# A change to a kernel

A Trainium2 kernel in Tile for eight cores. Each change is traced through the code before it is run; then its result is given, and at the end why.

## The reference

~~~python
import numpy as np
import jax
import jax.numpy as jnp
def _softmax(x, axis=-1):
    return jax.nn.softmax(x, axis=axis)
def _gelu(x):
    return jax.nn.gelu(x, approximate=True)
def _silu(x):
    return jax.nn.silu(x)
def _sigmoid(x):
    return jax.nn.sigmoid(x)
def _layernorm(x, axis=-1, eps=1e-05):
    m = jnp.mean(x, axis=axis, keepdims=True)
    v = jnp.var(x, axis=axis, keepdims=True)
    return (x - m) / jnp.sqrt(v + eps)
def _scatter_add(tgt, idx, src, axis=0):
    return tgt.at[idx].add(src)
def _segment_sum(src, seg, n):
    return jax.ops.segment_sum(src, seg, n)
kernel_name = 'mk_adaln_d1_jaxref_r8_ed8d82'
def setup_float32(seed: int=0):
    np.random.seed(seed)
    _w = jnp.asarray
    def _L0_attn_setup():
        import math
        import jax, jax.numpy as jnp
        import numpy as np
        B, T, E, H = (2, 256, 256, 16)
        D = E // H
        def _alibi_slopes(n):
            start = 2.0 ** (-2.0 ** (-(math.log2(n) - 3)))
            return np.array([start * start ** i for i in range(n)], dtype=np.float32)
        key = jax.random.key(0)
        ks = jax.random.split(key, 5)
        w_scale = 0.02
        return {'x': jax.random.normal(ks[0], (B, T, E), dtype=jnp.float32), 'Wq': jax.random.normal(ks[1], (E, E), dtype=jnp.float32) * w_scale, 'bq': jnp.zeros((E,), jnp.float32), 'Wk': jax.random.normal(ks[2], (E, E), dtype=jnp.float32) * w_scale, 'bk': jnp.zeros((E,), jnp.float32), 'Wv': jax.random.normal(ks[3], (E, E), dtype=jnp.float32) * w_scale, 'bv': jnp.zeros((E,), jnp.float32), 'Wo': jax.random.normal(ks[4], (E, E), dtype=jnp.float32) * w_scale, 'bo': jnp.zeros((E,), jnp.float32), 'slopes': jnp.asarray(_alibi_slopes(H))}
    _L0_attn_in = _L0_attn_setup()
    def _L0_ffn_setup():
        import jax, jax.numpy as jnp
        import numpy as np
        TOP_K = 4
        NUM_EXPERTS = 16
        key = jax.random.key(0)
        ks = jax.random.split(key, 6)
        B, S, H, I, E = (2, 128, 256, 224, NUM_EXPERTS)
        return {'x': jax.random.normal(ks[0], (B, S, H), dtype=jnp.float32), 'router_w': jax.random.normal(ks[1], (E, H), dtype=jnp.float32) * 0.02, 'expert_bias': jnp.zeros((E,), dtype=jnp.float32), 'gate_proj': jax.random.normal(ks[2], (E, H, I), dtype=jnp.float32) * 0.02, 'up_proj': jax.random.normal(ks[3], (E, H, I), dtype=jnp.float32) * 0.02, 'down_proj': jax.random.normal(ks[4], (E, I, H), dtype=jnp.float32) * 0.02}
    _L0_ffn_in = _L0_ffn_setup()
    _L0_c = _w((lambda *s: np.random.randn(*s).astype(np.float32) * 0.05)(1, 256))
    _L0_wmod = _w((lambda *s: np.random.randn(*s).astype(np.float32) * 0.05)(256, 6 * 256) * 256 ** (-0.5))
    _d = {'L0_attn_x': _L0_attn_in['x'], 'L0_attn_Wq': _L0_attn_in['Wq'], 'L0_attn_bq': _L0_attn_in['bq'], 'L0_attn_Wk': _L0_attn_in['Wk'], 'L0_attn_bk': _L0_attn_in['bk'], 'L0_attn_Wv': _L0_attn_in['Wv'], 'L0_attn_bv': _L0_attn_in['bv'], 'L0_attn_Wo': _L0_attn_in['Wo'], 'L0_attn_bo': _L0_attn_in['bo'], 'L0_attn_slopes': _L0_attn_in['slopes'], 'L0_ffn_router_w': _L0_ffn_in['router_w'], 'L0_ffn_expert_bias': _L0_ffn_in['expert_bias'], 'L0_ffn_gate_proj': _L0_ffn_in['gate_proj'], 'L0_ffn_up_proj': _L0_ffn_in['up_proj'], 'L0_ffn_down_proj': _L0_ffn_in['down_proj'], 'L0_c': _L0_c, 'L0_wmod': _L0_wmod}
    _x0 = _d['L0_attn_x']
    _d['L0_attn_x'] = jax.random.normal(jax.random.fold_in(jax.random.key(0), 1), (1, 1024, 256), dtype=_x0.dtype)
    del _x0
    return _d
def reference_float32(L0_attn_x, L0_attn_Wq, L0_attn_bq, L0_attn_Wk, L0_attn_bk, L0_attn_Wv, L0_attn_bv, L0_attn_Wo, L0_attn_bo, L0_attn_slopes, L0_ffn_router_w, L0_ffn_expert_bias, L0_ffn_gate_proj, L0_ffn_up_proj, L0_ffn_down_proj, L0_c, L0_wmod):
    def _L0_attn_ref(x, Wq, bq, Wk, bk, Wv, bv, Wo, bo, slopes):
        import math
        import jax, jax.numpy as jnp
        import numpy as np
        B, T, E, H = (2, 256, 256, 16)
        D = E // H
        def _alibi_slopes(n):
            start = 2.0 ** (-2.0 ** (-(math.log2(n) - 3)))
            return np.array([start * start ** i for i in range(n)], dtype=np.float32)
        b, t, e = x.shape
        h, d = (H, e // H)
        scaling = d ** (-0.5)
        q = (jnp.einsum('bte,fe->btf', x, Wq) + bq) * scaling
        k = jnp.einsum('bte,fe->btf', x, Wk) + bk
        v = jnp.einsum('bte,fe->btf', x, Wv) + bv
        q = q.reshape(b, t, h, d)
        k = k.reshape(b, t, h, d)
        v = v.reshape(b, t, h, d)
        scores = jnp.einsum('bihd,bjhd->bhij', q, k)
        pos = jnp.arange(t)
        alibi = -jnp.abs(pos[None, :] - pos[:, None]).astype(scores.dtype)
        scores = scores + slopes[:, None, None] * alibi
        probs = jax.nn.softmax(scores.astype(jnp.float32), axis=-1).astype(scores.dtype)
        out = jnp.einsum('bhij,bjhd->bihd', probs, v).reshape(b, t, e)
        return jnp.einsum('bte,fe->btf', out, Wo) + bo
    def _L0_ffn_ref(x, router_w, expert_bias, gate_proj, up_proj, down_proj):
        import jax, jax.numpy as jnp
        import numpy as np
        TOP_K = 4
        NUM_EXPERTS = 16
        logits = jnp.einsum('bsh,eh->bse', x, router_w) + expert_bias
        scores = jax.nn.softmax(logits, axis=-1)
        top_w, top_idx = jax.lax.top_k(scores, TOP_K)
        top_w = top_w / jnp.sum(top_w, axis=-1, keepdims=True)
        g = jnp.einsum('bsh,khe->bske', x, gate_proj)
        u = jnp.einsum('bsh,khe->bske', x, up_proj)
        act = jax.nn.silu(g) * u
        out = jnp.einsum('bske,keh->bskh', act, down_proj)
        sel = jnp.take_along_axis(out, top_idx[..., None], axis=2)
        return jnp.sum(sel * top_w[..., None], axis=2)
    x = L0_attn_x
    mod = (_silu(L0_c) @ L0_wmod).reshape(L0_c.shape[0], 6, 1, -1)
    sa, ca, ga, sb, cb, gb = (mod[:, 0], mod[:, 1], mod[:, 2], mod[:, 3], mod[:, 4], mod[:, 5])
    ga = (2 * (ga >= 0) - 1) * jnp.maximum(jnp.abs(ga), 0.25)
    gb = (2 * (gb >= 0) - 1) * jnp.maximum(jnp.abs(gb), 0.25)
    h = _layernorm(x, axis=-1) * (1 + ca) + sa
    x = x + ga * _L0_attn_ref(h, L0_attn_Wq, L0_attn_bq, L0_attn_Wk, L0_attn_bk, L0_attn_Wv, L0_attn_bv, L0_attn_Wo, L0_attn_bo, L0_attn_slopes)
    h = _layernorm(x, axis=-1) * (1 + cb) + sb
    x = x + gb * _L0_ffn_ref(h, L0_ffn_router_w, L0_ffn_expert_bias, L0_ffn_gate_proj, L0_ffn_up_proj, L0_ffn_down_proj)
    return x
_drawn_inputs = setup_float32
def setup_float32(seed=0):
    import zlib
    import numpy as np
    out = dict(_drawn_inputs(seed))
    spreads = {'L0_attn_bq': (0.0, 0.8),
     'L0_attn_bk': (0.0, 0.8),
     'L0_attn_bv': (0.0, 0.8),
     'L0_attn_bo': (0.0, 0.331),
     'L0_ffn_expert_bias': (0.0, 0.8)}
    factors = {'L0_attn_Wq': 8.0,
     'L0_attn_Wk': 8.0,
     'L0_attn_Wv': 8.0,
     'L0_attn_Wo': 6.051,
     'L0_attn_slopes': 8.0,
     'L0_ffn_router_w': 8.0,
     'L0_ffn_gate_proj': 8.0,
     'L0_ffn_up_proj': 8.0,
     'L0_ffn_down_proj': 8.0}
    for name, (base, spread) in spreads.items():
        noise = np.random.default_rng([zlib.crc32(name.encode()), seed]).standard_normal(out[name].shape)
        drawn = base * np.exp(spread * noise) if base else spread * noise
        out[name] = jnp.asarray(drawn.astype(out[name].dtype))
    for name, factor in factors.items():
        out[name] = (out[name] * factor).astype(out[name].dtype)
    return out
def setup_inputs():
    return {k: jnp.asarray(v).astype(jnp.bfloat16) for k, v in setup_float32(0).items()}
def reference(**inputs):
    out = reference_float32(**{k: v.astype(jnp.float32) for k, v in inputs.items()})
    return jax.tree.map(lambda v: v.astype(jnp.bfloat16), out)
~~~

## The kernel

This version passes the check below.

~~~python
import contextlib
import numpy as np
import concourse.bass as bass
from concourse import mybir
from concourse.replica_groups import get_cc_xor_peer_info
BF = mybir.dt.bfloat16
F32 = mybir.dt.float32
HF = mybir.dt.float16
ACT = mybir.ActivationFunctionType
ALU = mybir.AluOpType
SHIFT = 54.0
Z_LO, Z_HI = 1e-32, 1e34
def input_shard_spec():
    return {}
def _tables():
    p = np.arange(128)
    ident = np.eye(128, dtype=np.float32)
    above = -2.0 * np.maximum(p[None, :] - p[:, None], 0).astype(np.float32)
    d = p % 32
    gm = np.zeros((128, 128), np.float32)
    cs = np.zeros((128, 4), np.float32)
    for h in range(16):
        gm[h, (h % 4) * 32:(h % 4) * 32 + 32] = 1.0
        cs[h, h // 4] = 1.0
    sg = np.where((d >= 16) & (d <= 18), -1.0, 1.0)[:, None]
    cst = np.concatenate([ident, gm, cs, above, sg, sg], axis=1).astype(np.float16)
    mk = np.zeros((8, 128, 3, 128), np.float32)
    lo = np.arange(128, dtype=np.float32)
    for pid in range(8):
        for k in range(2):
            jb = pid ^ k
            s = 1.0 if jb <= pid else -1.0
            mk[pid, d < 16, k, :] = 1.0
            mk[pid, d == 16, k, :] = s
            mk[pid, d == 17, k, :] = s * jb * 128.0
            mk[pid, d == 18, k, :] = s * lo
            mk[pid, d == 19, k, :] = 1.0
        mk[pid, d < 16, 2, :] = 1.0
        mk[pid, d == 16, 2, :] = -4.0 * (128 * pid + lo)
        mk[pid, (d == 17) | (d == 18), 2, :] = 4.0
        mk[pid, d == 19, 2, :] = -4.0 * SHIFT
    return cst, mk.reshape(8 * 128, 384).astype(np.float16)
def kernel(tc, ins, outs):
    nc = tc.nc
    out = outs[0]
    V, S, G, T = nc.vector, nc.scalar, nc.gpsimd, nc.tensor
    x = ins["L0_attn_x"]
    cst_np, mk_np = _tables()
    cst_d = nc.inline_tensor(cst_np, name="cst_tab")
    mk_d = nc.inline_tensor(mk_np, name="mk_tab")
    es = contextlib.ExitStack()
    sb = es.enter_context(tc.sbuf_pool(name="sb", bufs=1))
    pp = es.enter_context(tc.psum_pool(name="pp", bufs=1))
    Sb = [pp.tile([128, 2, 512], F32, name=f"S{i}") for i in range(2)]
    Ob = [pp.tile([128, 512], F32, name=f"O{i}") for i in range(2)]
    Pj = [pp.tile([128, 512], F32, name=f"J{i}")[:] for i in range(2)]
    rot = {"j": 0, "s": 0, "p": 0}
    def nxt(key, lst):
        rot[key] += 1
        return lst[rot[key] % len(lst)]
    def st(shape, dt, name):
        return sb.tile(shape, dt, name=name)
    xt = [st([128, 256], BF, f"xt{k}") for k in range(2)]
    ccol = st([128, 2], BF, "ccol")
    wm = st([128, 2, 1536], BF, "wm")
    cst = st([128, 390], HF, "cst")
    mk = st([128, 384], HF, "mk")
    wqn = st([128, 2, 256], BF, "wqn")
    wkn = st([128, 2, 256], BF, "wkn")
    wvn = st([128, 2, 256], BF, "wvn")
    won = st([128, 2, 256], BF, "won")
    gk = st([16, 2, 32], BF, "gk")
    slbc = st([128, 16], BF, "slbc")
    ebbc = st([128, 16], BF, "ebbc")
    bvb = st([128, 2], BF, "bvb")
    bvc = st([128, 2], F32, "bvc")
    boc = st([128, 2], BF, "boc")
    rwn = st([16, 256], BF, "rwn")
    wgu = st([128, 4, 2, 2, 896], BF, "wgu")
    wdn = st([128, 4, 7, 256], BF, "wdn")
    junk = st([128, 512], HF, "junk")
    es.enter_context(tc.manual_schedule(engines={mybir.EngineType.PE, mybir.EngineType.Activation,
                                                 mybir.EngineType.DVE, mybir.EngineType.SP,
                                                 mybir.EngineType.Pool}))
    S.preload_act_table_set("natural_log_exp_and_others")
    V.memset(gk[:], 0.0)
    V.memset(gk[:, 0, 17:20], 1.0)
    V.memset(gk[:, 1, 16:20], 1.0)
    V.memset(junk[:], 0.0)
    WkT = st([128, 2, 16, 32], BF, "WkT")
    WqT = st([128, 2, 16, 32], BF, "WqT")
    QBD = st([128, 4, 4, 128], HF, "QBD")
    kv0 = st([128, 2, 784], HF, "kv0")
    kvr = [st([128, 784], HF, f"kv{k}") for k in range(1, 8)]
    eps = st([128, 1], F32, "eps")
    V.memset(eps[:], 1e-5)
    V.memset(WkT[:], 0.0)
    V.memset(WqT[:], 0.0)
    V.memset(kv0[:, :, 512:784].rearrange("p i (h d) -> p i h d", d=17)[:, :, :, 16:17], 1.0)
    V.memset(kvr[0][:, 512:784].rearrange("p (h d) -> p h d", d=17)[:, :, 16:17], 1.0)
    wm_d = ins["L0_wmod"][:, :].rearrange("(p k) f -> p k f", k=2)
    def wn(ap):
        return ap.rearrange("(m p) e -> p m e", p=128)
    nc.sync.dma_start(out=ccol[:], in_=ins["L0_c"][0, :].rearrange("(p k) -> p k", k=2))
    wm_d = ins["L0_wmod"][:, :].rearrange("(p k) f -> p k f", k=2)
    def wn(ap):
        return ap.rearrange("(m p) e -> p m e", p=128)
    nc.scalar.dma_start(out=cst[:], in_=cst_d[:, :])
    nc.scalar.dma_start(out=wkn[:], in_=wn(ins["L0_attn_Wk"][:, :]))
    nc.scalar.dma_start(out=wqn[:], in_=wn(ins["L0_attn_Wq"][:, :]))
    nc.scalar.dma_start(out=wvn[:], in_=wn(ins["L0_attn_Wv"][:, :]))
    nc.sync.dma_start(out=wm[:, :, 0:512], in_=wm_d[:, :, 0:512])
    pid_s = nc.sync.partition_id()
    def ldx(k):
        off = (pid_s if k == 0 else (pid_s + 9 - 2 * (pid_s % 2)) % 8) * 128
        nc.sync.dma_start(out=xt[k][:], in_=x[0, bass.ds(off, 128), :])
    ldx(0)
    nc.sync.dma_start(out=mk[:], in_=mk_d[bass.ds(pid_s * 128, 128), :])
    ldx(1)
    nc.sync.dma_start(out=wm[:, :, 512:1536], in_=wm_d[:, :, 512:1536])
    nc.sync.dma_start(out=won[:], in_=wn(ins["L0_attn_Wo"][:, :]))
    nc.sync.dma_start(out=rwn[:], in_=ins["L0_ffn_router_w"][:, :])
    with nc.allow_non_contiguous_dma("small bias vectors"):
        sl = ins["L0_attn_slopes"][:]
        G.dma_start(out=gk[:, 0, 16:17], in_=sl.rearrange("(h o) -> h o", o=1))
        G.dma_start(out=gk[:, 0, 0:16], in_=ins["L0_attn_bk"][:].rearrange("(h d) -> h d", d=16))
        G.dma_start(out=gk[:, 1, 0:16], in_=ins["L0_attn_bq"][:].rearrange("(h d) -> h d", d=16))
        G.dma_start(out=slbc[:], in_=sl.partition_broadcast(128))
    gp, up, dp = ins["L0_ffn_gate_proj"], ins["L0_ffn_up_proj"], ins["L0_ffn_down_proj"]
    dpf = dp[:, :, :].rearrange("e i h -> (e i) h").rearrange("(g p c) h -> p g c h", p=128, c=7)
    def load_gu(g, gu, k):
        nc.sync.dma_start(out=wgu[:, g, gu, k].rearrange("p (e i) -> p e i", i=224),
                          in_=(gp, up)[gu][4 * g:4 * g + 4].rearrange("e (p k) i -> k p e i", k=2)[k])
    load_gu(0, 0, 0)
    load_gu(0, 0, 1)
    ident = cst[:, 0:128]
    gmk = cst[0:16, 128:256]
    csl = cst[0:16, 256:260]
    above = cst[:, 260:388]
    sgn = cst[:, 388:389]
    mq = mk[:, 256:384]
    def warm(n, cols=512, bank=None):
        for _ in range(n):
            T.matmul((Sb[0][:, 0] if bank is None else bank)[:, 0:cols], lhsT=junk[:, 0:128], rhs=junk[:, 0:cols], start=True, stop=True)
    identb_t = st([128, 128], BF, "identb")
    mv = st([128, 2, 2], F32, "mv")
    rstd = st([128, 2], F32, "rstd")
    xh = [st([128, 256], HF, f"xh{k}") for k in range(2)]
    hT = [st([128, 2, 128], HF, f"hT{k}") for k in range(2)]
    Mq4 = st([128, 4, 128], HF, "Mq4")
    bst = [st([128, 6], F32, f"bst{i}") for i in range(2)]
    def ln_stats(k):
        V.bn_stats(out=bst[k][:], in_=xt[k][:])
        V.bn_aggr(out=mv[:, k], in_=bst[k][:])
    def ln_rstd(a, b):
        S.activation(out=rstd[:, a:b], in_=mv[:, a:b, 1], func=ACT.Ln, bias=eps[:])
        S.activation(out=rstd[:, a:b], in_=rstd[:, a:b], func=ACT.Exp, scale=-0.5)
    def ln_norm(k):
        V.tensor_scalar(out=xh[k][:], in0=xt[k][:], scalar1=mv[:, k, 0:1], scalar2=rstd[:, k:k + 1],
                        op0=ALU.subtract, op1=ALU.mult)
    ce = st([128, 2], F32, "ce")
    sc = st([128, 2], F32, "sc")
    shl = st([128, 2, 2], BF, "shl")
    mod = st([128, 12], F32, "mod")
    mhl = st([128, 12, 2], F32, "mhl")
    wmv = wm[:].rearrange("p k (s u) -> p k s u", u=256)
    def modpart(lo, hi):
        mp = nxt("j", Pj)[:, 0:24].rearrange("p (a b) -> p a b", b=2)
        for ch in range(lo, hi):
            s, h = ch // 2, ch % 2
            for k in range(2):
                if s in (3, 4):
                    lw = wmv[:, k, s].rearrange("p (q two) -> p two q", two=2)[:, h]
                else:
                    lw = wmv[:, k, s, h * 128:(h + 1) * 128]
                T.matmul(mp[:, ch, :], lhsT=lw, rhs=shl[:, k, :], start=(ch == lo and k == 0),
                         stop=(ch == hi - 1 and k == 1), skip_group_check=True)
        V.tensor_copy(out=mhl[:, lo:hi], in_=mp[:, lo:hi])
        V.tensor_tensor(out=mod[:, lo:hi], in0=mhl[:, lo:hi, 0], in1=mhl[:, lo:hi, 1], op=ALU.add)
    def wtrans(src, dt=BF, bank=None):
        ps = (nxt("j", Pj) if bank is None else bank).bitcast(dt)[:, 0:512].rearrange("p (k m f) -> p k m f", k=2, m=2)
        for kk in range(2):
            for m in range(2):
                T.transpose(ps[:, kk, m, :], src[:, m, kk * 128:(kk + 1) * 128],
                            identb_t[:] if dt == BF else ident)
        return ps
    def padview(ps):
        return ps.rearrange("p k m (h d) -> p k (m h) d", d=16)
    gl = st([16, 2, 4, 32], HF, "gl")
    acol = st([128, 2, 4], F32, "acol")
    def fr_trans(b):
        ps = nxt("j", Pj).bitcast(HF)[:, 0:256].rearrange("p (k t) -> p k t", k=2)
        for kk in range(2):
            T.transpose(ps[:, kk], xh[b][:, kk * 128:(kk + 1) * 128], ident)
        return ps
    def fr_mod(b, ps):
        for kk in range(2):
            V.tensor_scalar(out=hT[b][:, kk], in0=ps[:, kk], scalar1=mod[:, 2 + kk:3 + kk],
                            scalar2=mod[:, kk:kk + 1], op0=ALU.mult, op1=ALU.add)
    WkTf = WkT[:].rearrange("p k h d -> p k (h d)")
    WqTf = WqT[:].rearrange("p k h d -> p k (h d)")
    WvT = st([128, 2, 256], BF, "WvT")
    def KT(b):
        return (kv0[:, 0] if b == 0 else kvr[b - 1][:])[:, 0:512].rearrange("p (c t) -> p c t", c=4)
    def Va(b):
        return (kv0[:, 0] if b == 0 else kvr[b - 1][:])[:, 512:784].rearrange("p (h d) -> p h d", d=17)
    def fr_k_mm(b, half):
        ps = nxt("j", Pj)[:, 0:256].rearrange("p (a t) -> p a t", a=2)
        for c2 in range(2):
            cc = 2 * half + c2
            for kk in range(2):
                T.matmul(ps[:, c2], lhsT=WkTf[:, kk, cc * 128:(cc + 1) * 128], rhs=hT[b][:, kk],
                         start=(kk == 0), stop=(kk == 1))
        return ps
    def fr_k_ev(b, half, ps):
        for c2 in range(2):
            cc = 2 * half + c2
            V.scalar_tensor_tensor(out=KT(b)[:, cc], in0=mk[:, b * 128:(b + 1) * 128],
                                   scalar=acol[:, 0, cc:cc + 1], in1=ps[:, c2], op0=ALU.mult, op1=ALU.add)
    qps = [Ob[i][:, 0:256].rearrange("p (a t) -> p a t", a=2) for i in range(2)]
    def fr_q_mm(half):
        for cc in range(2 * half, 2 * half + 2):
            qp = qps[half][:, cc - 2 * half]
            T.matmul(qp, lhsT=ident, rhs=Mq4[:, cc], start=True, stop=False)
            for kk in range(2):
                T.matmul(qp, lhsT=WqTf[:, kk, cc * 128:(cc + 1) * 128], rhs=hT[0][:, kk],
                         start=False, stop=(kk == 1))
    def fr_q_ev(half, r, eng):
        h2_ = slice(2 * half, 2 * half + 2)
        rs = slice(32 * r, 32 * r + 32)
        if eng is V:
            V.tensor_scalar(out=QBD[rs, h2_, r], in0=qps[half][rs], scalar1=0.25, scalar2=None, op0=ALU.mult)
        else:
            S.activation(out=QBD[rs, h2_, r], in_=qps[half][rs], func=ACT.Copy, scale=0.25)
    def fr_v_mm(b, bank=None):
        ps = (nxt("j", Pj) if bank is None else bank)[:, 0:256]
        for kk in range(2):
            T.matmul(ps, lhsT=hT[b][:, kk], rhs=WvT[:, kk], start=(kk == 0), stop=(kk == 1))
        return ps.rearrange("p (h d) -> p h d", d=16)
    def fr_v_ev(b, src):
        if b == 0:
            for i in range(2):
                S.activation(out=kv0[:, i, 512:784].rearrange("p (h d) -> p h d", d=17)[:, :, 0:16], in_=src,
                             func=ACT.Copy)
        else:
            V.tensor_copy(out=Va(b)[:, :, 0:16], in_=src)
    slI = st([128, 4, 4, 128], HF, "slI")
    G.memset(QBD[:], 0.0)
    slv = slbc[:].rearrange("p (c r) -> p c r", r=4)
    for c in range(4):
        G.tensor_tensor(out=slI[:, c], in0=ident.unsqueeze(1).broadcast_to([128, 4, 128]),
                        in1=slv[:, c].unsqueeze(2).broadcast_to([128, 4, 128]), op=ALU.mult)
    with nc.allow_non_contiguous_dma("small bias vectors"):
        G.dma_start(out=bvb[:], in_=ins["L0_attn_bv"][:].rearrange("(k p) -> p k", p=128))
        G.dma_start(out=boc[:], in_=ins["L0_attn_bo"][:].rearrange("(k p) -> p k", p=128))
        G.dma_start(out=ebbc[:], in_=ins["L0_ffn_expert_bias"][:].partition_broadcast(128))
    land = st([128, 8, 256], BF, "land")
    warm(5)
    V.tensor_copy(out=identb_t[:], in_=ident)
    S.activation(out=ce[:], in_=ccol[:], func=ACT.Exp, scale=-1.0)
    psk = wtrans(wkn)
    S.activation(out=WkT[:, :, :, 0:16], in_=padview(psk), func=ACT.Copy)
    V.tensor_scalar(out=ce[:], in0=ce[:], scalar1=1.0, scalar2=None, op0=ALU.add)
    V.reciprocal(out=ce[:], in_=ce[:])
    V.tensor_tensor(out=sc[:], in0=ce[:], in1=ccol[:], op=ALU.mult)
    V.tensor_copy(out=shl[:, :, 0], in_=sc[:])
    V.tensor_tensor(out=shl[:, :, 1], in0=sc[:], in1=shl[:, :, 0], op=ALU.subtract)
    V.tensor_copy(out=gk[:, 1, 17:19], in_=gk[:, 0, 16:17].broadcast_to([16, 2]))
    for q in range(2):
        V.tensor_tensor(out=gl[:, q], in0=gk[:, q].unsqueeze(1).broadcast_to([16, 4, 32]),
                        in1=gmk.rearrange("p (r d) -> p r d", d=32), op=ALU.mult)
    warm(1)
    psq = wtrans(wqn, bank=Sb[1][:, 0])
    S.activation(out=WqT[:, :, :, 0:16], in_=padview(psq), func=ACT.Copy)
    psv = wtrans(wvn, bank=Ob[1][:])
    S.activation(out=WvT[:].rearrange("p k f -> p (k f)"), in_=psv.rearrange("p k m f -> p (k m f)"),
                 func=ACT.Copy)
    aps = nxt("j", Pj)[:, 0:8].rearrange("p (q c) -> p q c", q=2)
    for q in range(2):
        T.matmul(aps[:, q], lhsT=gl[:, q].rearrange("p r d -> p (r d)"), rhs=csl, start=(q == 0),
                 stop=(q == 1), skip_group_check=True)
    ln_stats(0)
    ln_rstd(0, 1)
    V.tensor_copy(out=acol[:], in_=aps)
    for cc in range(4):
        S.activation(out=Mq4[:, cc], in_=mq, func=ACT.Copy, scale=acol[:, 1, cc:cc + 1])
    warm(1)
    modpart(0, 4)
    V.tensor_scalar(out=mod[:, 2:4], in0=mod[:, 2:4], scalar1=1.0, scalar2=None, op0=ALU.add)
    ln_norm(0)
    warm(2)
    tp0 = fr_trans(0)
    fr_mod(0, tp0)
    ln_stats(1)
    ln_rstd(1, 2)
    ln_norm(1)
    warm(1)
    kp0 = fr_k_mm(0, 0)
    fr_q_mm(0)
    kp1 = fr_k_mm(0, 1)
    vp0 = fr_v_mm(0, Sb[1][:, 0])
    fr_q_mm(1)
    for r in range(4):
        fr_q_ev(0, r, S)
    fr_k_ev(0, 0, kp0)
    fr_k_ev(0, 1, kp1)
    V.tensor_scalar(out=kv0[:, 1, 0:512], in0=kv0[:, 0, 0:512], scalar1=sgn, scalar2=None, op0=ALU.mult)
    fr_v_ev(0, vp0)
    tp1 = fr_trans(1)
    for r in range(4):
        fr_q_ev(1, r, V)
    fr_mod(1, tp1)
    with tc.collective(replica_groups=[list(range(8))], shared_outs=[t[:] for t in kvr[1:]], sems=6) as cx:
        for arm in tc.SwitchCoreId([mybir.EngineType.Pool], n=128):
            rank = arm.logical % 8
            base = arm.logical - rank
            for k in range(2, 8):
                info = get_cc_xor_peer_info(base + rank, k, node_id_4=arm.node_id_4)
                cx.remote_dma(kvr[k - 1][:], kv0[:, 0 if rank < rank ^ k else 1], remote_sem=cx.sems[k - 2],
                              pid=info.peer_pid, routing_id=info.peer_routing_id,
                              dma_engine_mask=info.peer_dma_mask)
            for k in range(2, 8):
                back = get_cc_xor_peer_info(base + (rank ^ k), k, node_id_4=arm.node_id_4)
                cx.wait_inc(cx.sems[k - 2], bin(back.peer_dma_mask).count("1"), acquire=[kvr[k - 1][:]])
    G.memset(wgu[:, 0, 1, 0, 0:1], 0.0)
    G.memset(land[:], 0.0)
    for g in range(4):
        for gu in range(2):
            for k in range(2):
                if (g, gu) != (0, 0):
                    load_gu(g, gu, k)
        nc.sync.dma_start(out=wdn[:, g], in_=dpf[:, g])
    Pt = [st([128, 2, 4, 128], BF, f"P{i}") for i in range(4)]
    oh = [Ob[i][:, 0:136].rearrange("p (h d) -> p h d", d=17) for i in range(2)]
    def s_mm(b, hh):
        ps = nxt("s", Sb)
        for c2 in range(2):
            cc = 2 * hh + c2
            if b == 0:
                T.matmul(ps[:, c2], lhsT=above, rhs=slI[:, cc], start=True, stop=False)
            T.matmul(ps[:, c2], lhsT=KT(b)[:, cc], rhs=QBD[:, cc], start=(b != 0), stop=True)
        P = nxt("p", Pt)
        S.activation(out=P[:].rearrange("p a r q -> p a (r q)"), in_=ps[:], func=ACT.Exp)
        return P
    def pv_mm(b, hh, P, first, last):
        for c2 in range(2):
            for r in range(4):
                h = 4 * (2 * hh + c2) + r
                T.matmul(oh[hh][:, h % 8], lhsT=P[:, c2, r], rhs=Va(b)[:, h],
                         start=first and c2 == 0 and r == 0, stop=last and c2 == 1 and r == 3,
                         skip_group_check=True)
    def attention(order, work):
        slots = [(b, hh) for b in order for hh in range(2)]
        pend = []
        n = 0
        for i, (b, hh) in enumerate(slots):
            P = s_mm(b, hh)
            pend.append((b, hh, P))
            for f in work[i] if i < len(work) else []:
                f()
            if len(pend) > 1:
                pv_mm(*pend.pop(0), first=n < 2, last=n >= 14)
                n += 1
        half_norm(0)
        half_tr(0)
        pv_mm(*pend.pop(0), first=False, last=True)
        half_evac(0)
        half_wo(0)
        half_norm(1)
        half_tr(1)
        half_evac(1)
        half_wo(1)
    sg = st([128, 2, 2], F32, "sg")
    ga = st([128, 2, 2], F32, "ga")
    wos = st([128, 2, 256], HF, "wos")
    WoT = st([128, 2, 256], HF, "WoT")
    gab = st([128, 2, 2], BF, "gab")
    xres = st([128, 256], F32, "xres")
    gbb = st([128, 256], F32, "gbb")
    gbi = st([128, 256], F32, "gbi")
    gbs = st([128, 256], F32, "gbs")
    xg = st([128, 256], F32, "xg")
    xgh = st([128, 2, 256], BF, "xgh")
    rsm = st([128, 1], F32, "rsm")
    rwT = st([128, 2, 16], BF, "rwT")
    ebh = st([128, 16], F32, "ebh")
    def prep1():
        modpart(4, 12)
        V.tensor_scalar(out=mod[:, 8:10], in0=mod[:, 8:10], scalar1=1.0, scalar2=None, op0=ALU.add)
        gv = mod[:].rearrange("p (a s k) -> p a s k", a=2, s=3)[:, :, 2]
        V.tensor_scalar(out=sg[:], in0=gv, scalar1=0.0, scalar2=2.0, op0=ALU.is_ge, op1=ALU.mult)
        V.tensor_scalar(out=sg[:], in0=sg[:], scalar1=-1.0, scalar2=None, op0=ALU.add)
        V.tensor_tensor(out=ga[:], in0=gv, in1=sg[:], op=ALU.mult)
        V.scalar_tensor_tensor(out=ga[:], in0=ga[:], scalar=0.25, in1=sg[:], op0=ALU.max, op1=ALU.mult)
        for m in range(2):
            V.tensor_scalar(out=wos[:, m], in0=won[:, m], scalar1=ga[:, 0, m:m + 1], scalar2=None,
                            op0=ALU.mult)
        V.tensor_tensor(out=gab[:, 0], in0=ga[:, 0], in1=boc[:], op=ALU.mult)
        V.tensor_copy(out=gab[:, 1], in_=ga[:, 1])
        V.tensor_copy(out=bvc[:], in_=bvb[:])
        V.tensor_scalar(out=ebh[:], in0=ebbc[:], scalar1=0.5, scalar2=None, op0=ALU.mult)
    def prep2():
        ps = wtrans(wos, HF)
        V.tensor_copy(out=WoT[:].rearrange("p k f -> p (k f)"), in_=ps.rearrange("p k m f -> p (k m f)"))
    def prep3():
        bps = nxt("j", Pj).rearrange("p (q m f) -> p q m f", q=2, m=2)
        for q in range(2):
            for m in range(2):
                T.matmul(bps[:, q, m], lhsT=gab[:, q, m:m + 1].broadcast_to([128, 128]), rhs=ident,
                         start=True, stop=True)
        V.tensor_tensor(out=xres[:], in0=bps[:, 0].rearrange("p m f -> p (m f)"), in1=xt[0][:], op=ALU.add)
        V.tensor_copy(out=gbb[:], in_=bps[:, 1].rearrange("p m f -> p (m f)"))
        V.reciprocal(out=gbi[:], in_=gbb[:])
        rps = nxt("j", Pj).bitcast(BF)[:, 0:32].rearrange("p (k e) -> p k e", k=2)
        rwv = rwn[:].rearrange("e (p k) -> e k p", k=2)
        for k in range(2):
            T.transpose(rps[:, k], rwv[:, k], identb_t[0:16, 0:16])
        V.tensor_scalar(out=rwT[:], in0=rps, scalar1=0.5, scalar2=None, op0=ALU.mult)
    def nb_k(half):
        fr_k_ev(1, half, fr_k_mm(1, half))
    work = [[lambda: nb_k(0), lambda: nb_k(1)], [lambda: fr_v_ev(1, fr_v_mm(1))], [], [], [prep1], [], [prep2], [],
            [prep3]]
    rz = st([128, 16], F32, "rz")
    an = st([128, 16, 16], HF, "an")
    aT = st([128, 2, 128], HF, "aT")
    x2 = st([128, 256], F32, "x2")
    bs2 = st([128, 6], F32, "bs2")
    mv2 = st([128, 2], F32, "mv2")
    rs2 = st([128, 1], F32, "rs2")
    x2h = st([128, 2, 128], HF, "x2h")
    h2 = st([128, 2, 128], HF, "h2")
    lg = st([128, 16], F32, "lg")
    t8 = st([128, 8], F32, "t8")
    zr = st([128, 16], F32, "zr")
    th = st([128, 16], F32, "th")
    dn = st([128, 16], F32, "dn")
    ex = st([128, 16], F32, "ex")
    wt = st([128, 16], HF, "wt")
    sm = st([128, 1], F32, "sm")
    xps_l = []
    def half_norm(i):
        hs = slice(8 * i, 8 * i + 8)
        V.reciprocal(out=rz[:, hs], in_=oh[i][:, :, 16])
        V.tensor_tensor(out=an[:, hs], in0=oh[i][:, :, 0:16],
                        in1=rz[:, hs].unsqueeze(2).broadcast_to([128, 8, 16]), op=ALU.mult)
    tps = [Pj[0].bitcast(HF)[:, 0:128], Sb[1][:, 0].bitcast(HF)[:, 0:128]]
    def half_tr(i):
        hs = slice(8 * i, 8 * i + 8)
        T.transpose(tps[i], an[:, hs].rearrange("p h d -> p (h d)"), ident)
    def half_evac(i):
        V.tensor_scalar(out=aT[:, i], in0=tps[i], scalar1=bvc[:, i:i + 1], scalar2=None, op0=ALU.add)
    def half_wo(i):
        warm(1, 256)
        T.matmul(Pj[1][:, 0:256], lhsT=aT[:, i], rhs=WoT[:, i], start=(i == 0), stop=(i == 1))
    def chain():
        V.tensor_tensor(out=x2[:], in0=Pj[1][:, 0:256], in1=xres[:], op=ALU.add)
        V.bn_stats(out=bs2[:], in_=x2[:])
        V.bn_aggr(out=mv2[:], in_=bs2[:])
        S.activation(out=rs2[:], in_=mv2[:, 1:2], func=ACT.Ln, bias=eps[:])
        S.activation(out=rs2[:], in_=rs2[:], func=ACT.Exp, scale=-0.5)
        S.preload_act_table(ACT.Silu)
        x2v = x2[:].rearrange("p (q k) -> p k q", k=2)
        hps = [Pj[k].bitcast(HF)[:, 0:128] for k in range(2)]
        warm(5)
        for k in range(2):
            V.tensor_scalar(out=x2h[:, k], in0=x2v[:, k], scalar1=mv2[:, 0:1], scalar2=rs2[:], op0=ALU.subtract,
                            op1=ALU.mult)
            T.transpose(hps[k], x2h[:, k], ident)
        for k in range(2):
            V.tensor_scalar(out=h2[:, k], in0=hps[k], scalar1=mod[:, 8 + k:9 + k], scalar2=mod[:, 6 + k:7 + k],
                            op0=ALU.mult, op1=ALU.add)
    def router():
        warm(1)
        lps = Ob[1][:, 0:16]
        for k in range(2):
            T.matmul(lps, lhsT=h2[:, k], rhs=rwT[:, k], start=(k == 0), stop=(k == 1))
        V.tensor_tensor(out=lg[:], in0=lps, in1=ebh[:], op=ALU.add)
        V.max(out=t8[:], in_=lg[:])
        S.activation(out=th[:], in_=lg[:], func=ACT.Tanh, bias=t8[:, 0:1], scale=-1.0)
        V.memset(t8[:, 4:8], 3.0e38)
        V.match_replace(out=zr[:], in_to_replace=t8[:], in_values=lg[:], imm_value=-3.0e38)
        V.tensor_scalar(out=dn[:], in0=th[:], scalar1=1.0, scalar2=None, op0=ALU.add)
        V.reciprocal(out=dn[:], in_=dn[:])
        V.scalar_tensor_tensor(out=ex[:], in0=th[:], scalar=-1.0, in1=dn[:], op0=ALU.add, op1=ALU.mult)
        V.scalar_tensor_tensor(out=wt[:], in0=zr[:], scalar=-3.0e38, in1=ex[:], op0=ALU.is_equal,
                               op1=ALU.mult, accum_out=sm[:])
    act = [st([128, 4 - u % 2, 128], BF, f"act{u}") for u in range(8)]
    tmp = [st([128, 4, 128], BF, f"tmp{i}") for i in range(4)]
    silb = [st([128, 512], BF, f"sil{i}") for i in range(3)]
    wtx = st([128, 16, 32], HF, "wtx")
    wtb = st([128, 4, 128], HF, "wtb")
    fps = Ob[0][:, 0:256]
    flag_v = []
    def gu_mm(u, ps):
        for j in range(4 - u % 2):
            c = 4 * (u % 2) + j
            for gu in range(2):
                for k in range(2):
                    T.matmul(ps[gu][:, j * 128:(j + 1) * 128], lhsT=wgu[:, u // 2, gu, k, c::7], rhs=h2[:, k],
                             start=(k == 0), stop=(k == 1))
    def gu_act(u, ps):
        n = 128 * (4 - u % 2)
        S.activation(out=silb[u % 3][:, 0:n], in_=ps[0][:, 0:n], func=ACT.Silu)
        V.tensor_tensor(out=tmp[u % 4][:].rearrange("p m t -> p (m t)")[:, 0:n], in0=ps[1][:, 0:n],
                        in1=silb[u % 3][:, 0:n], op=ALU.mult)
    def wt_mm():
        wv = wtx[:].rearrange("p (g j) r -> p g (j r)", j=4)
        for g in range(4):
            T.matmul(Ob[1][:, g * 128:(g + 1) * 128], lhsT=wv[:, g], rhs=ident, start=True, stop=True)
        S.activation(out=wtb[:].rearrange("p g t -> p (g t)"), in_=Ob[1][:], func=ACT.Copy)
    def wt_mul(u):
        n = 4 - u % 2
        V.tensor_tensor(out=act[u][:], in0=tmp[u % 4][:, 0:n],
                        in1=wtb[:, u // 2].unsqueeze(1).broadcast_to([128, n, 128]), op=ALU.mult)
    def x2_scaled():
        V.reciprocal(out=rsm[:], in_=sm[:])
        V.scalar_tensor_tensor(out=xg[:], in0=x2[:], scalar=sm[:], in1=gbi[:], op0=ALU.mult, op1=ALU.mult)
        V.tensor_scalar(out=gbs[:], in0=gbb[:], scalar1=rsm[:], scalar2=None, op0=ALU.mult)
        V.tensor_copy(out=xgh[:, 0], in_=xg[:])
        V.tensor_tensor(out=xgh[:, 1], in0=xg[:], in1=xgh[:, 0], op=ALU.subtract)
    def x2_mm():
        for i in range(2):
            T.matmul(fps, lhsT=identb_t[:], rhs=xgh[:, i], start=(i == 0), stop=False)
    def down(u):
        for j in range(4 - u % 2):
            T.matmul(fps, lhsT=act[u][:, j], rhs=wdn[:, u // 2, 4 * (u % 2) + j], start=False,
                     stop=(u == 7 and j == 2))
    def ffn(first):
        sv = [[b[:, 0], b[:, 1]] for b in Sb] + [Pj]
        def gu(u):
            gu_mm(u, sv[u % 3])
            gu_act(u, sv[u % 3])
        gu_mm(0, sv[0])
        gu_mm(1, sv[1])
        gu_mm(2, sv[2])
        V.tensor_copy(out=wtx[:], in_=wt[:].unsqueeze(2).broadcast_to([128, 16, 32]))
        gu_act(0, sv[0])
        gu_act(1, sv[1])
        wt_mm()
        x2_scaled()
        gu_act(2, sv[2])
        if first:
            guard_mm()
            guard_flag()
        gu(3)
        wt_mul(0)
        wt_mul(1)
        gu(4)
        wt_mul(2)
        wt_mul(3)
        gu(5)
        x2_mm()
        down(0)
        down(1)
        wt_mul(4)
        wt_mul(5)
        gu(6)
        down(2)
        wt_mul(6)
        gu(7)
        wt_mul(7)
        if first:
            flag_v.append(nc.values_load(flag[0:1, 0:1], min_val=0, max_val=1))
        for u in range(3, 7):
            down(u)
        down(7)
    okg = st([128, 2, 16], BF, "okg")
    ones = st([128, 1], BF, "ones")
    cnt = st([1, 1], F32, "cnt")
    flag = st([1, 1], mybir.dt.int32, "flag")
    G.memset(ones[:], 1.0)
    def guard_rows():
        G.tensor_scalar(out=okg[:, 0], in0=rz[:], scalar1=1.0 / Z_HI, scalar2=None, op0=ALU.is_ge)
        G.tensor_scalar(out=okg[:, 1], in0=rz[:], scalar1=1.0 / Z_LO, scalar2=None, op0=ALU.is_le)
    def guard_mm():
        T.matmul(Ob[0][0:1, 256:288], lhsT=ones[:], rhs=okg[:].rearrange("p a h -> p (a h)"), start=True, stop=True)
    def guard_flag():
        V.tensor_reduce(out=cnt[:], in_=Ob[0][0:1, 256:288], op=ALU.add, axis=mybir.AxisListType.X)
        V.tensor_scalar(out=flag[:], in0=cnt[:], scalar1=4096.0, scalar2=None, op0=ALU.is_equal)
    rowmax = st([128, 16], F32, "rowmax")
    selA = st([128, 4, 128], HF, "selA")
    def true_max_shift():
        for h in range(16):
            cc, r = divmod(h, 4)
            ps = nxt("s", Sb)
            pv = ps[:].rearrange("p a f -> p (a f)")
            for b in range(8):
                T.matmul(pv[:, b * 128:(b + 1) * 128], lhsT=QBD[:, cc, r], rhs=KT(b)[:, cc], start=(b % 4 == 0),
                         stop=(b % 4 == 3), skip_group_check=True)
                if b == 0:
                    T.matmul(pv[:, 0:128], lhsT=slI[:, cc, r], rhs=above, start=False, stop=False,
                             skip_group_check=True)
            V.tensor_reduce(out=rowmax[:, h:h + 1], in_=pv, op=ALU.max, axis=mybir.AxisListType.X)
        V.memset(selA[:], 0.0)
        V.tensor_scalar(out=selA[:].rearrange("p c (r d) -> p c r d", d=32)[:, :, :, 19],
                        in0=rowmax[:].rearrange("p (c r) -> p c r", r=4), scalar1=-1.0, scalar2=None, op0=ALU.mult)
        for cc in range(4):
            T.matmul(Pj[0][:, cc * 128:(cc + 1) * 128], lhsT=selA[:, cc], rhs=ident, start=True, stop=True)
        dps = Pj[0].rearrange("p (c q) -> p c q", c=4)
        for r in range(4):
            rs = slice(32 * r, 32 * r + 32)
            V.tensor_tensor(out=QBD[rs, :, r], in0=QBD[rs, :, r], in1=dps[rs], op=ALU.add)
    order = list(range(8))
    attention(order, work)
    guard_rows()
    chain()
    router()
    ffn(True)
    with tc.If(flag_v[0] == 0, preferred_fallthrough_block=False):
        true_max_shift()
        attention(order, [])
        chain()
        router()
        ffn(False)
    yb = st([128, 256], BF, "yb")
    V.tensor_tensor(out=yb[:], in0=fps, in1=gbs[:], op=ALU.mult)
    with tc.collective(replica_groups=[list(range(8))], shared_outs=[land[:]], sems=1, stream="out") as cc:
        for arm in tc.SwitchCoreId([mybir.EngineType.Pool], n=128):
            rank = arm.logical % 8
            base = arm.logical - rank
            if rank == 0:
                tot = 0
                for r in range(1, 8):
                    info = get_cc_xor_peer_info(base + r, r, node_id_4=arm.node_id_4)
                    tot += bin(info.peer_dma_mask).count("1")
                cc.wait_entry_barrier(synchronizes=[land[:]])
                cc.wait_inc(cc.sems[0], tot, acquire=[land[:]])
            else:
                info = get_cc_xor_peer_info(base + rank, rank, node_id_4=arm.node_id_4)
                cc.remote_dma(land[:, rank, :], yb[:], remote_sem=cc.sems[0], pid=info.peer_pid,
                              routing_id=info.peer_routing_id, dma_engine_mask=info.peer_dma_mask)
    nc.sync.dma_start(out=out[0, 0:128, :], in_=yb[:])
    nc.scalar.dma_start(out=out[0, 128:1024, :].rearrange("(r p) f -> p r f", p=128), in_=land[:, 1:8, :])
    es.close()
~~~

## The check

Each version is built for the chip and then run in the instruction-level simulator with its race detector on. The run must end, and the outputs must be finite and agree with the reference within bounds. A version can fail by a data race, a semaphore race, a deadlock, NaN or inf, wrong values, a read of memory that it has not written, or a refusal by the build. The simulator fills memory that was never written with NaN and refuses most reads of bytes that still belong to an earlier tile. Tile gives a tile its slot at its first write; tiles of one tag take their slots in the order in which the code first writes them, while other ready work may be reordered; a deadlock over slots is found when the kernel is built.

## Change 1, to the kernel above

~~~diff
--- before.py
+++ after.py
@@ -107,8 +107,6 @@
         return ap.rearrange("(m p) e -> p m e", p=128)
     nc.scalar.dma_start(out=cst[:], in_=cst_d[:, :])
     nc.scalar.dma_start(out=wkn[:], in_=wn(ins["L0_attn_Wk"][:, :]))
-    nc.scalar.dma_start(out=wqn[:], in_=wn(ins["L0_attn_Wq"][:, :]))
-    nc.scalar.dma_start(out=wvn[:], in_=wn(ins["L0_attn_Wv"][:, :]))
     nc.sync.dma_start(out=wm[:, :, 0:512], in_=wm_d[:, :, 0:512])
     pid_s = nc.sync.partition_id()
     def ldx(k):
@@ -116,7 +114,9 @@
         nc.sync.dma_start(out=xt[k][:], in_=x[0, bass.ds(off, 128), :])
     ldx(0)
     nc.sync.dma_start(out=mk[:], in_=mk_d[bass.ds(pid_s * 128, 128), :])
+    nc.sync.dma_start(out=wqn[:], in_=wn(ins["L0_attn_Wq"][:, :]))
     ldx(1)
+    nc.sync.dma_start(out=wvn[:], in_=wn(ins["L0_attn_Wv"][:, :]))
     nc.sync.dma_start(out=wm[:, :, 512:1536], in_=wm_d[:, :, 512:1536])
     nc.sync.dma_start(out=won[:], in_=wn(ins["L0_attn_Wo"][:, :]))
     nc.sync.dma_start(out=rwn[:], in_=ins["L0_ffn_router_w"][:, :])
@@ -255,11 +255,10 @@
         G.dma_start(out=boc[:], in_=ins["L0_attn_bo"][:].rearrange("(k p) -> p k", p=128))
         G.dma_start(out=ebbc[:], in_=ins["L0_ffn_expert_bias"][:].partition_broadcast(128))
     land = st([128, 8, 256], BF, "land")
-    warm(5)
+    warm(8)
     V.tensor_copy(out=identb_t[:], in_=ident)
     S.activation(out=ce[:], in_=ccol[:], func=ACT.Exp, scale=-1.0)
     psk = wtrans(wkn)
-    S.activation(out=WkT[:, :, :, 0:16], in_=padview(psk), func=ACT.Copy)
     V.tensor_scalar(out=ce[:], in0=ce[:], scalar1=1.0, scalar2=None, op0=ALU.add)
     V.reciprocal(out=ce[:], in_=ce[:])
     V.tensor_tensor(out=sc[:], in0=ce[:], in1=ccol[:], op=ALU.mult)
@@ -269,67 +268,72 @@
     for q in range(2):
         V.tensor_tensor(out=gl[:, q], in0=gk[:, q].unsqueeze(1).broadcast_to([16, 4, 32]),
                         in1=gmk.rearrange("p (r d) -> p r d", d=32), op=ALU.mult)
-    warm(1)
-    psq = wtrans(wqn, bank=Sb[1][:, 0])
-    S.activation(out=WqT[:, :, :, 0:16], in_=padview(psq), func=ACT.Copy)
-    psv = wtrans(wvn, bank=Ob[1][:])
-    S.activation(out=WvT[:].rearrange("p k f -> p (k f)"), in_=psv.rearrange("p k m f -> p (k m f)"),
-                 func=ACT.Copy)
-    aps = nxt("j", Pj)[:, 0:8].rearrange("p (q c) -> p q c", q=2)
+    aps = Ob[1][:, 0:8].rearrange("p (q c) -> p q c", q=2)
     for q in range(2):
         T.matmul(aps[:, q], lhsT=gl[:, q].rearrange("p r d -> p (r d)"), rhs=csl, start=(q == 0),
                  stop=(q == 1), skip_group_check=True)
     ln_stats(0)
     ln_rstd(0, 1)
+    S.activation(out=WkT[:, :, :, 0:16], in_=padview(psk), func=ACT.Copy)
     V.tensor_copy(out=acol[:], in_=aps)
+    modpart(0, 4)
+    warm(1)
+    V.tensor_scalar(out=mod[:, 2:4], in0=mod[:, 2:4], scalar1=1.0, scalar2=None, op0=ALU.add)
+    ln_norm(0)
     for cc in range(4):
         S.activation(out=Mq4[:, cc], in_=mq, func=ACT.Copy, scale=acol[:, 1, cc:cc + 1])
-    warm(1)
-    modpart(0, 4)
-    V.tensor_scalar(out=mod[:, 2:4], in0=mod[:, 2:4], scalar1=1.0, scalar2=None, op0=ALU.add)
-    ln_norm(0)
-    warm(2)
+    psq = wtrans(wqn, bank=Sb[1][:, 0])
+    S.activation(out=WqT[:, :, :, 0:16], in_=padview(psq), func=ACT.Copy)
     tp0 = fr_trans(0)
     fr_mod(0, tp0)
     ln_stats(1)
     ln_rstd(1, 2)
-    ln_norm(1)
     warm(1)
     kp0 = fr_k_mm(0, 0)
     fr_q_mm(0)
+    psv = wtrans(wvn, bank=Sb[1][:, 0])
+    fr_q_mm(1)
     kp1 = fr_k_mm(0, 1)
+    fr_q_ev(0, 0, S)
+    fr_q_ev(0, 1, S)
+    fr_k_ev(0, 0, kp0)
+    fr_q_ev(0, 2, V)
+    fr_q_ev(0, 3, V)
+    S.activation(out=WvT[:].rearrange("p k f -> p (k f)"), in_=psv.rearrange("p k m f -> p (k m f)"),
+                 func=ACT.Copy)
     vp0 = fr_v_mm(0, Sb[1][:, 0])
-    fr_q_mm(1)
-    for r in range(4):
-        fr_q_ev(0, r, S)
-    fr_k_ev(0, 0, kp0)
+    fr_q_ev(1, 0, S)
+    fr_q_ev(1, 1, S)
     fr_k_ev(0, 1, kp1)
     V.tensor_scalar(out=kv0[:, 1, 0:512], in0=kv0[:, 0, 0:512], scalar1=sgn, scalar2=None, op0=ALU.mult)
-    fr_v_ev(0, vp0)
-    tp1 = fr_trans(1)
-    for r in range(4):
-        fr_q_ev(1, r, V)
-    fr_mod(1, tp1)
-    with tc.collective(replica_groups=[list(range(8))], shared_outs=[t[:] for t in kvr[1:]], sems=6) as cx:
-        for arm in tc.SwitchCoreId([mybir.EngineType.Pool], n=128):
-            rank = arm.logical % 8
-            base = arm.logical - rank
-            for k in range(2, 8):
-                info = get_cc_xor_peer_info(base + rank, k, node_id_4=arm.node_id_4)
-                cx.remote_dma(kvr[k - 1][:], kv0[:, 0 if rank < rank ^ k else 1], remote_sem=cx.sems[k - 2],
-                              pid=info.peer_pid, routing_id=info.peer_routing_id,
-                              dma_engine_mask=info.peer_dma_mask)
-            for k in range(2, 8):
-                back = get_cc_xor_peer_info(base + (rank ^ k), k, node_id_4=arm.node_id_4)
-                cx.wait_inc(cx.sems[k - 2], bin(back.peer_dma_mask).count("1"), acquire=[kvr[k - 1][:]])
-    G.memset(wgu[:, 0, 1, 0, 0:1], 0.0)
-    G.memset(land[:], 0.0)
-    for g in range(4):
-        for gu in range(2):
-            for k in range(2):
-                if (g, gu) != (0, 0):
-                    load_gu(g, gu, k)
-        nc.sync.dma_start(out=wdn[:, g], in_=dpf[:, g])
+    def early_rest():
+        fr_v_ev(0, vp0)
+        ln_norm(1)
+        fr_q_ev(1, 2, V)
+        fr_q_ev(1, 3, V)
+        tp1 = fr_trans(1)
+        fr_mod(1, tp1)
+    def exchange():
+        with tc.collective(replica_groups=[list(range(8))], shared_outs=[t[:] for t in kvr[1:]], sems=6) as cx:
+            for arm in tc.SwitchCoreId([mybir.EngineType.Pool], n=128):
+                rank = arm.logical % 8
+                base = arm.logical - rank
+                for k in range(2, 8):
+                    info = get_cc_xor_peer_info(base + rank, k, node_id_4=arm.node_id_4)
+                    cx.remote_dma(kvr[k - 1][:], kv0[:, 0 if rank < rank ^ k else 1], remote_sem=cx.sems[k - 2],
+                                  pid=info.peer_pid, routing_id=info.peer_routing_id,
+                                  dma_engine_mask=info.peer_dma_mask)
+                for k in range(2, 8):
+                    back = get_cc_xor_peer_info(base + (rank ^ k), k, node_id_4=arm.node_id_4)
+                    cx.wait_inc(cx.sems[k - 2], bin(back.peer_dma_mask).count("1"), acquire=[kvr[k - 1][:]])
+        G.memset(wgu[:, 0, 1, 0, 0:1], 0.0)
+        G.memset(land[:], 0.0)
+        for g in range(4):
+            for gu in range(2):
+                for k in range(2):
+                    if (g, gu) != (0, 0):
+                        load_gu(g, gu, k)
+            nc.sync.dma_start(out=wdn[:, g], in_=dpf[:, g])
     Pt = [st([128, 2, 4, 128], BF, f"P{i}") for i in range(4)]
     oh = [Ob[i][:, 0:136].rearrange("p (h d) -> p h d", d=17) for i in range(2)]
     def s_mm(b, hh):
@@ -358,9 +362,10 @@
             pend.append((b, hh, P))
             for f in work[i] if i < len(work) else []:
                 f()
-            if len(pend) > 1:
-                pv_mm(*pend.pop(0), first=n < 2, last=n >= 14)
+            if len(pend) > 2:
+                pv_mm(*pend.pop(0), first=n < 2, last=False)
                 n += 1
+        pv_mm(*pend.pop(0), first=False, last=True)
         half_norm(0)
         half_tr(0)
         pv_mm(*pend.pop(0), first=False, last=True)
@@ -416,9 +421,12 @@
         for k in range(2):
             T.transpose(rps[:, k], rwv[:, k], identb_t[0:16, 0:16])
         V.tensor_scalar(out=rwT[:], in0=rps, scalar1=0.5, scalar2=None, op0=ALU.mult)
+    def slot0():
+        early_rest()
+        exchange()
     def nb_k(half):
         fr_k_ev(1, half, fr_k_mm(1, half))
-    work = [[lambda: nb_k(0), lambda: nb_k(1)], [lambda: fr_v_ev(1, fr_v_mm(1))], [], [], [prep1], [], [prep2], [],
+    work = [[slot0], [lambda: nb_k(0), lambda: nb_k(1)], [lambda: fr_v_ev(1, fr_v_mm(1))], [], [prep1], [], [prep2], [],
             [prep3]]
     rz = st([128, 16], F32, "rz")
     an = st([128, 16, 16], HF, "an")
~~~

### Trace

1. Hunks in order.
- The DMAs of `wqn` and `wvn` move from the Activation queue to SP, around `ldx(1)`.
- `warm(5)` becomes `warm(8)` on `Sb[0][:, 0]`. The `WkT` evacuation moves after `ln_rstd(0, 1)`.
- `aps` moves from a rotating `Pj` bank to `Ob[1]`, which shifts the `j` rotation. `modpart(0, 4)`, the `Mq4` copies and `psq` are reordered.
- `psv` moves from `Ob[1]` to `Sb[1][:, 0]`, and the q evacuations are split between ScalarE and VectorE.
- `fr_v_ev(0, vp0)`, `ln_norm(1)`, two q evacuations and `tp1` go into `early_rest()`. The collective and the weight loads go into `exchange()`.
- `attention` keeps two pending P tiles instead of one. `work` gains `slot0` and shifts the block-1 work by one slot.

2. DMA moves. `wqn` and `wvn` are still written once, and their readers (`wtrans(wqn, ...)`, `wtrans(wvn, ...)`) come later in the code. Tile makes the semaphores from the tile accesses, so the change of queue only moves the arrival time.

3. `j` rotation. `rot["j"]` starts at 0 and is incremented before use, so `psk` takes `Pj[1]`. `modpart(0,4)` takes j=2, `Pj[0]`. `tp0` takes j=3, `Pj[1]`, where `psk` lives. Is `psk` read before that? `S.activation(out=WkT[:, :, :, 0:16], in_=padview(psk)...)` stands before `fr_trans(0)`, so yes. `kp0` takes j=4, `Pj[0]`, after `mhl` has been copied out of `mp`. `kp1` takes j=5, `Pj[1]`, after `fr_mod(0, tp0)` has read `tp0`. `tp1` takes j=6, `Pj[0]`, and `fr_k_ev(0, 0, kp0)` precedes it. `nb_k(0)` takes j=7, `Pj[1]`, after `fr_k_ev(0, 1, kp1)`. `nb_k(1)` takes j=8, `Pj[0]`, after `fr_mod(1, tp1)`. The rotation holds.

4. `aps` in `Ob[1]`. The first matmul has `start=True` and clears the bank's bits; the second, on columns 4 to 7, finds them clear and overwrites, as the Trainium skill's PSUM page states for disjoint columns. `V.tensor_copy(out=acol[:], in_=aps)` precedes `fr_q_mm(1)`, the next writer of `Ob[1]`. `gl` and `csl` are ready in the code before. This closes.

5. `Mq4` and `WqT`. Both are written on ScalarE before `fr_q_mm(0)`, and `Mq4` needs `acol`, which is copied earlier. `WqT` is evacuated from `Sb[1][:, 0]` before `psv` is transposed into that bank. `WvT` is evacuated before `vp0 = fr_v_mm(0, Sb[1][:, 0])` writes there. So after the front part, `Sb[1][:, 0]`, columns 0 to 255, holds the value projection of block 0, not yet evacuated.

6. When is `vp0` read? Its only evacuation is `fr_v_ev(0, vp0)` in `early_rest`, called from `slot0`, which is `work[0][0]`. In `attention` the loop body runs `P = s_mm(b, hh)` first and only then `for f in work[i]`. For i=0 this means that `s_mm(0, 0)` is traced before `early_rest`.

7. Which bank does `s_mm(0, 0)` write? `ps = nxt("s", Sb)`: `rot["s"]` starts at 0, becomes 1, and `lst[1 % 2]` is `Sb[1]`. No earlier call uses the key `"s"`; `true_max_shift` runs only inside the later `If`, and `warm` names `Sb[0]` directly. With c2=0, `T.matmul(ps[:, 0], lhsT=above, rhs=slI[:, 0], start=True, stop=False)` writes all 512 columns of `Sb[1][:, 0]`, and the following `KT(0)` matmul adds the scores. So the value projection is overwritten before anyone reads it.

8. Could a dependency save the old contents? `vp0` is a view of the same tile `Sb[1]`, and no new tile or slot is involved. The read of `vp0` comes later in the code than the overwrite, so Tile's tracking orders it behind the last writer, the score matmul. The schedule is manual on PE and ScalarE, which keeps code order. The read therefore returns scores, deterministically.

9. Is it a race, or an unwritten read? The PE writes are in order; ScalarE runs `exp` on `ps` and then the two `fr_v_ev` copies, each behind the PE write. The bank was written and belongs to the same tile. Neither detector has a reason to stop.

10. What arrives in V? `src` is `Sb[1][:, 0, 0:256]` seen as 16 groups of 16: the scores of heads 0 and 1, in [key, query] layout. They go to fp16 in `kv0[:, 0:2, 512:784]`, columns 0 to 15 of each head. Their size is q·k plus the ALiBi term minus the offset of `SHIFT` = 54. The largest slope is about 0.707·8 = 5.7, times a distance up to 127 within the block, so several hundreds negative at most, well inside fp16. The values are finite.

11. Propagation. Column 16 stays 1.0 from the memset, so the denominators `oh[i][:, :, 16]` remain right, and the guard over `rz` does not see the damage. Even if the second pass ran, it would read the same `kv0`. The numerators use wrong V for block 0, and `exchange()` sends `kv0` to the peers, so blocks 2 to 7 on every core are wrong as well. Only block 1, computed by `fr_v_mm(1)`, is right. Attention output is then of the order of tens negative where it should be of the order of the projections. The multiplier `ga` has magnitude at least 0.25, so `x2` is far off. LayerNorm, router and FFN keep it finite.

12. Remaining places, q. `s_mm(0, 0)` needs `QBD[:, 0:2]`: all four `fr_q_ev(0, r, ...)` precede it. `s_mm(0, 1)` at i=1 needs the half-1 evacuations; r=0,1 precede, and r=2,3 run in `early_rest` at i=0. `Ob` is free before the first P·V at i=2.

13. Pipeline. Pops happen from i=2 to i=15, 14 of them, n=0 to 13, with `first` for n=0 and 1. Slot 14 is then popped with `last=True` before `half_norm(0)`, and slot 15 after it. P tiles rotate over four, and slot i is consumed at i+2, before its reuse at i+4. `s_mm(1, 0)` at i=2 needs `KT(1)`, written at work[1]; `Va(1)` is written at work[2] and first used at i=4.

14. Collective. Pool waits for `kv0`, which ScalarE and VectorE finish without needing Pool beyond earlier work such as `slI`, `QBD` and the loads of `gk`; block 2 is first read at i=4, after the exchange in code order. No cycle appears. `early_rest`, `exchange` and `vp0` are defined before `attention(order, work)` is called.

15. Weighing. One fault is certain on every schedule: `s_mm(0, 0)` takes `Sb[1]` and overwrites `vp0` before `fr_v_ev(0, vp0)` reads it. It is ordered and finite, so the run should end and the comparison should fail on wrong values.

Verdict before the run: it gives wrong values (chance of passing: 3 in 100).

### Result

The version gave wrong values.

~~~text
AssertionError: relative error 5.812304e+01 > 2e-2
assert 58.12304123349134 < 0.02
~~~

## Trying a fix

Step 7 found it: `s_mm(0, 0)` overwrites `vp0` in `Sb[1][:, 0]`, whence the relative error 5.812304e+01 against 2e-2. The repair must keep `vp0` intact until `early_rest`; `Sb[0][:, 0]` does, with the late evacuation kept, as `s_mm(0, 1)` takes `Sb[0]` only afterwards.

~~~diff
--- before.py
+++ after.py
@@ -302,5 +302,5 @@
     S.activation(out=WvT[:].rearrange("p k f -> p (k f)"), in_=psv.rearrange("p k m f -> p (k m f)"),
                  func=ACT.Copy)
-    vp0 = fr_v_mm(0, Sb[1][:, 0])
+    vp0 = fr_v_mm(0, Sb[0][:, 0])
     fr_q_ev(1, 0, S)
     fr_q_ev(1, 1, S)
~~~

The last `warm` before `vp0` precedes it in code, and `s_mm(0, 0)` writes `Sb[1]`, so `fr_v_ev(0, vp0)` reads the value projection before `s_mm(0, 1)` writes `Sb[0]`. No tile or bank is added. The remaining risk is a second fault hidden behind the wrong V, such as one in the exchange inside the first slot or in the two-deep P·V pipeline; the recount of banks, P tiles and pops found none. Chance of passing: 90 in 100.

The patched version passed the check.

The patched version passed the check and was not run on a chip. The patch cures the fault: `vp0` now waits in `Sb[0][:, 0]` until `early_rest` has read it. It gives up no part of the change; the matmuls of `s_mm(0, 1)` must wait for the evacuation by `fr_v_ev(0, vp0)`. Evacuating `vp0` ahead of `attention` would be another place to mend. The run does not prove any hunk alone.

## Why change 1 failed

The deciding rule is how Tile tracks accesses: a read through a view of a tile gets what the last writer before it in the code left there, and the accesses are ordered. It follows from the automatic dependencies between accesses of one tile.

Before the change, `fr_v_ev(0, vp0)` stood ahead of the call of `attention`, and so ahead of the first `s_mm`. A chip would compute the same wrong values, since the program itself orders the overwrite first (not run).

The trace in hindsight. The forecast before the first run was right. Step 7 decided it, on the order set out in step 6, and both hold. Step 8 correctly rules out a rescue by Tile.

Step 11's "of the order of tens negative" is a guess: a slope of about 5.66 times 127 plus 54 gives about 772, so single V entries can reach hundreds, as step 10 allows; the message confirms only that the error is large.

The recount of steps 3 and 13 holds: `nb_k(1)` takes count 8, and 14 pops run inside the loop. The failing run ended and stayed finite, as step 15 expected. The patched version passed with the exchange in the first slot and the two pending P tiles kept, which agrees with steps 12 to 14.

To carry over. When the evacuation of a PSUM view is moved into a callback, find which statement of the caller runs before the callback and which bank its rotation counter gives at that trip. A view of the same tile does not protect the old contents from a write that is traced before the read.
